# A change to a kernel

A Trainium2 kernel in Tile for eight cores. Each change is traced through the code before it is run; then its result is given, and at the end why.

## The inputs

From the reference program:

~~~python
kernel_name = 'mk_decoder_preln_d1_seqx_r4_25435a'
~~~

The reference program's inputs, by name, type and shape, before any split over the cores:

~~~text
x: bfloat16 [8, 512, 256]
ctx_1024: bfloat16 [8, 64, 256]
L0_attn_Wq: bfloat16 [256, 256]
L0_attn_bq: bfloat16 [256]
L0_attn_Wk: bfloat16 [256, 256]
L0_attn_bk: bfloat16 [256]
L0_attn_Wv: bfloat16 [256, 256]
L0_attn_bv: bfloat16 [256]
L0_attn_Wo: bfloat16 [256, 256]
L0_xattn_ln_gamma: bfloat16 [256]
L0_xattn_ln_beta: bfloat16 [256]
L0_xattn_w_q: bfloat16 [256, 1024]
L0_xattn_w_kv: bfloat16 [256, 2048]
L0_xattn_w_out: bfloat16 [1024, 256]
L0_xattn_b_out: bfloat16 [256]
L0_xattn_gate: bfloat16 [1]
L0_ffn_proj: bfloat16 [256, 16]
L0_ffn_C1: bfloat16 [16, 128]
L0_ffn_Win1: bfloat16 [257, 128]
L0_ffn_Wout1: bfloat16 [1024, 128]
L0_ffn_C2: bfloat16 [16, 128]
L0_ffn_Win2: bfloat16 [1025, 128]
L0_ffn_Wout2: bfloat16 [256, 128]
~~~

## The kernel

This version passes the check below.

~~~python
import numpy as np
import ml_dtypes
import concourse.bass as bass
import concourse.tile as tile
from concourse import mybir
from concourse.kernels.custom_comms.mesh import tile_mesh_allgather_device
BF = mybir.dt.bfloat16
F32 = mybir.dt.float32
AF = mybir.ActivationFunctionType
OP = mybir.AluOpType
AX = mybir.AxisListType
def input_shard_spec():
    b = ("core_a", "core_b", "hbm")
    return {"x": (b, None, None), "ctx_1024": (b, None, None)}
def _consts():
    bf = ml_dtypes.bfloat16
    ident = np.eye(128, dtype=np.float32)
    blk = np.zeros((128, 8, 16), np.float32)
    for hp in range(8):
        blk[:64, hp, 2 * hp] = 1.0
        blk[64:, hp, 2 * hp + 1] = 1.0
    sel = np.zeros((128, 8, 128), np.float32)
    for h in range(16):
        sel[h, h // 2, (h % 2) * 64 : (h % 2) * 64 + 64] = 1.0
    mrow = np.zeros((128, 8), np.float32)
    mrow[127, 0:4] = -4.0e9
    mrow[0, 4:8] = -4.0e9
    cb = np.concatenate([ident, mrow, blk.reshape(128, 128), sel.reshape(128, 1024)], axis=1).astype(bf)
    invk = np.tile(1.0 / np.arange(1, 17, dtype=np.float32), (128, 1))
    kv = np.tile(np.arange(1, 17, dtype=np.float32), (128, 1))
    m32 = np.ones((128, 32), np.float32)
    m32[:, 0] = 0.0
    m32[:, 16] = 0.0
    cf = np.concatenate([invk, kv, m32], axis=1).astype(np.float32)
    return cb, cf
def kernel(tc, ins, outs):
    nc = tc.nc
    V, S, G, T, SP = nc.vector, nc.scalar, nc.gpsimd, nc.tensor, nc.sync
    x_in = ins["x"]
    out = outs[0]
    cb_np, cf_np = _consts()
    cb_d = nc.inline_tensor(cb_np, name="cb_c")
    cf_d = nc.inline_tensor(cf_np, name="cf_c")
    from contextlib import ExitStack
    with ExitStack() as es:
        cp = es.enter_context(tc.tile_pool(name="const", bufs=1))
        wp = es.enter_context(tc.tile_pool(name="work", bufs=2))
        ps = es.enter_context(tc.tile_pool(name="ps", bufs=2, space=bass.MemoryType.PSUM))
        pools = [es.enter_context(tc.tile_pool(name=f"pm{k}", bufs=1, space=bass.MemoryType.PSUM)) for k in range(4)]
        def const(shape, dt, name):
            return cp.tile(shape, dt, name=name)
        def slot():
            return ps.tile([128, 1024], F32, name="slot")
        turn = [0]
        banks = [(1, 2, 3)]
        def misc(shape, dt=F32, k=None):
            if k is None:
                turn[0] += 1
                k = banks[0][turn[0] % len(banks[0])]
            return pools[k].tile(list(shape), dt, name=f"misc{k}")
        x_sb = const([128, 4, 256], BF, "x_sb")
        xv = x_in[0].rearrange("(i p) e -> p i e", p=128)
        cb = const([128, 136 + 128 + 1024], BF, "cb")
        cf = const([128, 64], F32, "cf")
        wqk = const([128, 2, 2, 256], BF, "wqk")
        rows = const([128, 128], BF, "rows")
        rows2 = const([128, 128], BF, "rows2")
        wv = const([128, 2, 256], BF, "wv")
        wo = const([128, 2, 256], BF, "wo")
        bvb = const([128, 256], BF, "bvb")
        ctx = const([64, 256], BF, "ctx")
        wkv = const([128, 2, 2048], BF, "wkv")
        wxq = const([128, 2, 1024], BF, "wxq")
        wxo = const([128, 8, 256], BF, "wxo")
        gb = const([128, 257], BF, "gb")
        proj = const([128, 2, 16], BF, "proj")
        c12 = const([16, 2, 128], BF, "c12")
        win1 = const([128, 2, 128], BF, "win1")
        wout1 = const([128, 8, 128], BF, "wout1")
        win2 = const([128, 8, 128], BF, "win2")
        wout2 = const([128, 2, 128], BF, "wout2")
        wqkT = const([128, 2, 2, 16, 32], BF, "wqkT")
        Vs = const([128, 4, 16, 17], BF, "Vs")
        kvbd = const([128, 2, 8, 128], BF, "kvbd")
        def two(n):
            return ins[n].rearrange("(a p) e -> p a e", p=128)
        V.memset(rows[:], 0.0)
        V.memset(wqkT[:], 0.0)
        V.memset(rows2[:], 0.0)
        V.memset(Vs[:, :, :, 16:17], 1.0)
        qbd = [const([128, 4, 4, 128], BF, f"qbd{k}") for k in range(3)]
        G.memset(qbd[0][:], 0.0)
        rv = rows.rearrange("p (j d) -> p j d", j=4)
        SP.dma_start(out=x_sb[:, 0:2, :], in_=xv[:, 0:2, :])
        S.dma_start(out=cb[:, 0:136], in_=cb_d[:, 0:136])
        SP.dma_start(out=x_sb[:, 2:4, :], in_=xv[:, 2:4, :])
        S.dma_start(out=wqk[:, 1], in_=two("L0_attn_Wk"))
        S.preload_act_table_set("natural_log_exp_and_others")
        SP.dma_start(out=rv[0:4, :, 0:16], in_=ins["L0_attn_bq"].rearrange("(g j d) -> g j d", g=4, j=4))
        SP.dma_start(out=rv[4:8, :, 0:16], in_=ins["L0_attn_bk"].rearrange("(g j d) -> g j d", g=4, j=4))
        SP.dma_start(out=wqk[:, 0], in_=two("L0_attn_Wq"))
        SP.dma_start(out=wv[:], in_=two("L0_attn_Wv"))
        G.dma_start(out=bvb[:], in_=ins["L0_attn_bv"][:].unsqueeze(0).broadcast_to([128, 256]))
        G.dma_start(out=cf[:], in_=cf_d[:, :])
        SP.dma_start(out=wo[:], in_=two("L0_attn_Wo"))
        SP.dma_start(out=ctx[:], in_=ins["ctx_1024"][0])
        SP.dma_start(out=wkv[:], in_=two("L0_xattn_w_kv"))
        SP.dma_start(out=wxq[:], in_=two("L0_xattn_w_q"))
        SP.dma_start(out=wxo[:], in_=two("L0_xattn_w_out"))
        G.memset(qbd[1][:], 0.0)
        G.memset(kvbd[:, 0], 0.0)
        G.memset(kvbd[:, 1], 0.0)
        G.dma_start(out=rows2[0:2, :], in_=ins["L0_xattn_ln_gamma"].rearrange("(a p) -> a p", a=2))
        G.dma_start(out=rows2[2:4, :], in_=ins["L0_xattn_ln_beta"].rearrange("(a p) -> a p", a=2))
        G.dma_start(out=rows2[4:5, :], in_=ins["L0_ffn_Win1"][256:257, :])
        G.dma_start(out=rows2[5:6, :], in_=ins["L0_ffn_Win2"][1024:1025, :])
        G.dma_start(out=gb[:, 0:256], in_=ins["L0_xattn_b_out"][:].unsqueeze(0).broadcast_to([128, 256]))
        G.dma_start(out=gb[:, 256:257], in_=ins["L0_xattn_gate"][:].unsqueeze(0).broadcast_to([128, 1]))
        G.dma_start(out=cb[:, 136:], in_=cb_d[:, 136:])
        G.memset(qbd[2][:], 0.0)
        SP.dma_start(out=proj[:], in_=two("L0_ffn_proj"))
        SP.dma_start(out=c12[:, 0, :], in_=ins["L0_ffn_C1"][:, :])
        SP.dma_start(out=c12[:, 1, :], in_=ins["L0_ffn_C2"][:, :])
        SP.dma_start(out=win1[:], in_=ins["L0_ffn_Win1"][0:256, :].rearrange("(a p) r -> p a r", p=128))
        SP.dma_start(out=wout1[:], in_=two("L0_ffn_Wout1"))
        SP.dma_start(out=win2[:], in_=ins["L0_ffn_Win2"][0:1024, :].rearrange("(a p) r -> p a r", p=128))
        SP.dma_start(out=wout2[:], in_=two("L0_ffn_Wout2"))
        ident = cb[:, 0:128]
        mrow = cb[:, 128:136]
        blk = cb[:, 136:264].rearrange("p (a c) -> p a c", a=8)
        sel = cb[:, 264:].rearrange("p (a c) -> p a c", a=8)
        invk = cf[:, 0:16]
        kvec = cf[:, 16:32]
        m32 = cf[:, 32:64]
        _eps = {}
        def epsc(v):
            if v not in _eps:
                t = const([128, 1], F32, f"eps{len(_eps)}")
                V.memset(t[:], v)
                _eps[v] = t
            return _eps[v][:]
        for v in (1e-5, 1e-10, float(-np.log(2.0))):
            epsc(v)
        def stats(src, n, name, eps, scale=1.0, lnb=0.0):
            st = wp.tile([128, n, 6], F32, name=name + "st")
            mv = wp.tile([128, n, 2], F32, name=name + "mv")
            for i, s in enumerate(src):
                V.bn_stats(st[:, i, :], s)
                V.bn_aggr(mv[:, i, :], st[:, i, :])
            lr = wp.tile([128, n], F32, name=name + "lr")
            r = wp.tile([128, n], F32, name=name + "r")
            S.activation(lr[:], mv[:, :, 1], AF.Ln, bias=epsc(eps), scale=scale)
            S.activation(r[:], lr[:], AF.Exp, scale=-0.5, bias=lnb)
            return mv, r
        xnT = const([128, 2, 512], BF, "xnT")
        cols = const([128, 8], F32, "cols")
        ms = tc.manual_schedule(engines={mybir.EngineType.PE, mybir.EngineType.Activation, mybir.EngineType.DVE})
        ms.__enter__()
        def wTp(w, ec, k):
            p = misc([128, 256], BF, k=k)
            for fc in range(2):
                T.transpose(p[:, fc * 128 : fc * 128 + 128], wqk[:, w, fc, ec * 128 : ec * 128 + 128], ident)
            return p
        def wTc(w, ec, p):
            S.copy(wqkT[:, w, ec, :, 0:16], p.rearrange("p (h d) -> p h d", h=16))
        def xnp(h, mv0, r0):
            p = misc([128, 2, 256], BF, k=2 + h)
            for i in range(2):
                xn = wp.tile([128, 256], BF, name="xn", bufs=4)
                V.tensor_scalar(xn[:], x_sb[:, 2 * h + i, :], mv0[:, i, 0:1], r0[:, i : i + 1], op0=OP.subtract, op1=OP.mult)
                for ec in range(2):
                    T.transpose(p[:, ec, i * 128 : i * 128 + 128], xn[:, ec * 128 : ec * 128 + 128], ident)
            return p
        a0 = stats([x_sb[:, i, :] for i in range(2)], 2, "ln0", 1e-5)
        w0 = wTp(1, 0, 0)
        w1 = wTp(1, 1, 1)
        wTc(1, 0, w0)
        a1 = stats([x_sb[:, 2 + i, :] for i in range(2)], 2, "ln0", 1e-5)
        p0 = xnp(0, *a0)
        p1 = xnp(1, *a1)
        wTc(1, 1, w1)
        V.tensor_copy(xnT[:, :, 0:256], p0[:])
        V.tensor_copy(xnT[:, :, 256:512], p1[:])
        w0 = wTp(0, 0, 0)
        w1 = wTp(0, 1, 1)
        wTc(0, 0, w0)
        wTc(0, 1, w1)
        pr = misc([128, 8], BF, k=2)
        T.transpose(pr[:], rows[0:8, :], ident[0:8, 0:8])
        V.tensor_copy(cols[:], pr[:])
        QT = const([128, 4, 4, 128], BF, "QT")
        KT = const([128, 4, 512], BF, "KT")
        def kproj(g, eng):
            p = misc([128, 512])
            for ec in range(2):
                T.matmul(p[:, 0:512], lhsT=wqkT[:, 1, ec, 4 * g : 4 * g + 4, :].rearrange("p h d -> p (h d)"), rhs=xnT[:, ec, :], start=ec == 0, stop=ec == 1)
            if eng == 0:
                S.activation(KT[:, g, :], p[:, 0:512], AF.Identity, bias=cols[:, 4 + g : 5 + g])
            else:
                V.tensor_scalar(KT[:, g, :], p[:, 0:512], cols[:, 4 + g : 5 + g], None, op0=OP.add)
        def qproj(i):
            p = misc([128, 512])
            for g in range(4):
                for ec in range(2):
                    T.matmul(p[:, g * 128 : g * 128 + 128], lhsT=wqkT[:, 0, ec, 4 * g : 4 * g + 4, :].rearrange("p h d -> p (h d)"), rhs=xnT[:, ec, i * 128 : i * 128 + 128], start=ec == 0, stop=ec == 1)
            if i == 0:
                for j in range(4):
                    V.tensor_scalar(qbd[0][32 * j : 32 * j + 32, 0, j, :], p[32 * j : 32 * j + 32, 0:128], cols[32 * j : 32 * j + 32, 0:1], None, op0=OP.add)
            V.tensor_tensor(QT[:, i], p[:, 0:512].rearrange("p (g q) -> p g q", g=4), cols[:, 0:4].unsqueeze(2).broadcast_to([128, 4, 128]), op=OP.add)
            for ga, gb_ in ((1, 2), (2, 4)) if i == 0 else ((0, 4),):
                for j in range(4):
                    G.tensor_copy(qbd[i % 3][32 * j : 32 * j + 32, ga:gb_, j, :], QT[32 * j : 32 * j + 32, i, ga:gb_, :])
        kproj(0, 0)
        qproj(0)
        ms.__exit__(None, None, None)
        def transp4(src, dst):
            p = misc([128, 2, 256], BF)
            for ec in range(2):
                for fc in range(2):
                    T.transpose(p[:, ec, fc * 128 : fc * 128 + 128], src[:, fc, ec * 128 : ec * 128 + 128], ident)
            V.tensor_copy(dst, p[:])
        wvT = const([128, 2, 256], BF, "wvT")
        def vproj():
            transp4(wv, wvT[:])
            for kt in range(4):
                p = misc([128, 256])
                for ec in range(2):
                    T.matmul(p[:], lhsT=xnT[:, ec, kt * 128 : kt * 128 + 128], rhs=wvT[:, ec, :], start=ec == 0, stop=ec == 1)
                V.tensor_tensor(Vs[:, kt, :, 0:16], p.rearrange("p (h d) -> p h d", h=16), bvb.rearrange("p (h d) -> p h d", h=16), op=OP.add)
        atts = {}
        sa_exp = []
        def sa(i):
            att = wp.tile([128, 256], BF, name="att", bufs=4)
            atts[i] = att
            o = misc([128, 16, 17], k=i)
            pend = []
            def pv(g, Ps):
                for j in range(4):
                    for kt in range(4):
                        T.matmul(o[:, 4 * g + j, :], lhsT=Ps[kt // 2][:, kt % 2, j, :], rhs=Vs[:, kt, 4 * g + j, :], start=kt == 0, stop=kt == 3)
                if g == 3:
                    r = wp.tile([128, 16], F32, name="sar")
                    V.reciprocal(r[:], o[:, :, 16])
                    V.tensor_tensor(
                        att.rearrange("p (j d) -> p j d", j=16),
                        o[:, :, 0:16],
                        r[:].unsqueeze(2).broadcast_to([128, 16, 16]),
                        op=OP.mult,
                    )
            for u in range(8):
                g, kh = u // 2, u % 2
                sl = slot()
                for k2 in range(2):
                    kt = 2 * kh + k2
                    mk = 0 if (i == 0 and kt == 3) else 4 if (i == 3 and kt == 0) else None
                    T.matmul(sl[:, k2 * 512 : k2 * 512 + 512], lhsT=KT[:, g, kt * 128 : kt * 128 + 128], rhs=qbd[i % 3][:, g].rearrange("p j q -> p (j q)"), start=True, stop=mk is None)
                    if mk is not None:
                        q = 0 if mk == 0 else 127
                        T.matmul(sl[:, k2 * 512 : k2 * 512 + 512].rearrange("p (j q) -> p j q", j=4)[:, :, q : q + 1], lhsT=ident, rhs=mrow[:, mk : mk + 4], start=False, stop=True)
                P = wp.tile([128, 2, 4, 128], BF, name="P", bufs=6)
                sa_exp.append(S.activation(P.rearrange("p a b c -> p (a b c)"), sl[:], AF.Exp, scale=0.25))
                if kh == 0 and g > 0:
                    pv(g - 1, pend)
                    pend = []
                pend.append(P)
                yield u
            pv(3, pend)
        woT = const([128, 2, 256], BF, "woT")
        Gm = const([128, 2, 1024], BF, "Gm")
        U = const([128, 8, 256], BF, "U")
        wout1T = const([128, 1024], BF, "wout1T")
        wout2T = const([128, 256], BF, "wout2T")
        bt = const([1, 256], BF, "bt")
        ones1 = const([1, 128], BF, "ones1")
        V.memset(ones1[:], 1.0)
        cols2 = const([128, 6], F32, "cols2")
        def precompute():
            transp4(wo, woT[:])
            ctxT = const([128, 2, 64], BF, "ctxT")
            p = misc([128, 2, 64], BF)
            for ec in range(2):
                T.transpose(p[:, ec, :], ctx[:, ec * 128 : ec * 128 + 128], ident[0:64, 0:64])
            V.tensor_copy(ctxT[:], p[:])
            yield
            for w in range(2):
                p = misc([128, 8, 64])
                for hp in range(8):
                    for ec in range(2):
                        T.matmul(p[:, hp, :], lhsT=wkv[:, ec, w * 1024 + hp * 128 : w * 1024 + hp * 128 + 128], rhs=ctxT[:, ec, :], start=ec == 0, stop=ec == 1)
                for a in range(2):
                    V.tensor_copy(kvbd[64 * a : 64 * a + 64, w, :, 64 * a : 64 * a + 64], p[64 * a : 64 * a + 64])
                yield
            wxqT = const([128, 8, 256], BF, "wxqT")
            for q in range(2):
                p = misc([128, 4, 256], BF)
                for h4 in range(4):
                    for ec in range(2):
                        hp = 4 * q + h4
                        T.transpose(p[:, h4, ec * 128 : ec * 128 + 128], wxq[:, ec, hp * 128 : hp * 128 + 128], ident)
                V.tensor_copy(wxqT[:, 4 * q : 4 * q + 4, :], p[:])
            yield
            for ec in range(2):
                for q in range(2):
                    p = misc([128, 4, 128])
                    for h4 in range(4):
                        hp = 4 * q + h4
                        T.matmul(p[:, h4, :], lhsT=wxqT[:, hp, ec * 128 : ec * 128 + 128], rhs=kvbd[:, 0, hp, :], start=True, stop=True)
                    V.tensor_copy(Gm[:, ec, q * 512 : q * 512 + 512], p.rearrange("p a b -> p (a b)"))
                yield
            e2 = const([128, 1], F32, "e2")
            th = const([128, 1], F32, "th")
            with tc.issue_after(sa_exp[-1].ins):
                S.activation(e2[:], gb[:, 256:257], AF.Exp, scale=2.0)
            V.tensor_scalar(e2[:], e2[:], 1.0, None, op0=OP.add)
            V.reciprocal(e2[:], e2[:])
            V.tensor_scalar(th[:], e2[:], -2.0, 1.0, op0=OP.mult, op1=OP.add)
            G.tensor_scalar(bt[:], gb[0:1, 0:256], th[0:1, :], None, op0=OP.mult)
            for q in range(4):
                p = misc([128, 2, 256])
                for h2 in range(2):
                    T.matmul(p[:, h2, :], lhsT=kvbd[:, 1, 2 * q + h2, :], rhs=wxo[:, 2 * q + h2, :], start=True, stop=True)
                V.tensor_scalar(U[:, 2 * q : 2 * q + 2, :], p[:], th[:], None, op0=OP.mult)
                if q % 2:
                    yield
            pr = misc([128, 6], BF)
            T.transpose(pr[:], rows2[0:6, :], ident[0:6, 0:6])
            V.tensor_copy(cols2[:], pr[:])
            p = misc([128, 8, 128], BF)
            for o8 in range(8):
                T.transpose(p[:, o8, :], wout1[:, o8, :], ident)
            V.tensor_copy(wout1T[:], p.rearrange("p a b -> p (a b)"))
            p = misc([128, 2, 128], BF)
            for o2 in range(2):
                T.transpose(p[:, o2, :], wout2[:, o2, :], ident)
            V.tensor_copy(wout2T[:], p.rearrange("p a b -> p (a b)"))
            yield
        def ln_T(k, src, eps, scale, dst, name, affine, keep=None):
            mv, r = stats([src[:]], 1, name, eps, scale)
            if keep is not None:
                (S.copy if k == 3 else V.tensor_copy)(keep[:], src[:])
            z = wp.tile([128, 256], BF, name=name + "z")
            V.tensor_scalar(z[:], src[:], mv[:, 0, 0:1], r[:, 0:1], op0=OP.subtract, op1=OP.mult)
            p = misc([128, 2, 128], BF, k=k)
            for ec in range(2):
                T.transpose(p[:, ec, :], z[:, ec * 128 : ec * 128 + 128], ident)
            if affine:
                for ec in range(2):
                    V.tensor_scalar(dst[:, ec, :], p[:, ec, :], cols2[:, ec : 1 + ec], cols2[:, 2 + ec : 3 + ec], op0=OP.mult, op1=OP.add)
            else:
                V.tensor_copy(dst[:], p[:])
        last_act = {}
        rT_inst = {}
        res = {}
        def xa(i, att):
            p = misc([128, 2, 128], BF, k=i)
            for fc in range(2):
                T.transpose(p[:, fc, :], att[:, fc * 128 : fc * 128 + 128], ident)
            attT = wp.tile([128, 2, 128], BF, name="attT")
            V.tensor_copy(attT[:], p[:])
            def x1_mm(y, start, stop):
                T.matmul(y[:], lhsT=ident, rhs=x_sb[:, i, :], start=start, stop=False)
                for fc in range(2):
                    T.matmul(y[:], lhsT=attT[:, fc, :], rhs=woT[:, fc, :], start=False, stop=stop and fc == 1)
            x1 = misc([128, 256], k=i)
            x1_mm(x1, True, True)
            x2T = wp.tile([128, 2, 128], BF, name="x2T")
            ln_T(i, x1, 1e-10, 1.0 + 1e-5, x2T, "l1", True)
            px = wp.tile([128, 8, 128], BF, name="px")
            n = 8 if i == 3 else 4
            for h0 in range(0, 8, n):
                s = slot() if i == 3 else misc([128, 512], k=i)
                for h4 in range(n):
                    hp = h0 + h4
                    for ec in range(2):
                        T.matmul(s[:, h4 * 128 : h4 * 128 + 128], lhsT=Gm[:, ec, hp * 128 : hp * 128 + 128], rhs=x2T[:, ec, :], start=ec == 0, stop=ec == 1)
                S.activation(px[:, h0 : h0 + n, :].rearrange("p a b -> p (a b)"), s[:], AF.Exp, scale=0.125)
            den = misc([16, 128], k=i)
            for hp in range(8):
                T.matmul(den[:], lhsT=blk[:, hp, :], rhs=px[:, hp, :], start=hp == 0, stop=hp == 7)
            ld = wp.tile([16, 128], F32, name="ld")
            rT = wp.tile([16, 128], BF, name="rT")
            S.activation(ld[:], den[:], AF.Ln)
            rT_inst[i] = S.activation(rT[:], ld[:], AF.Exp, scale=-1.0)
            if i == 3:
                yield
            pn = wp.tile([128, 8, 128], BF, name="pn")
            for h0 in range(0, 8, n):
                rb = (slot() if i == 3 else misc([128, 512], k=i)).rearrange("p (a b) -> p a b", b=128)
                for h4 in range(n):
                    T.matmul(rb[:, h4, :], lhsT=sel[0:16, h0 + h4, :], rhs=rT[:], start=True, stop=True)
                V.tensor_tensor(pn[:, h0 : h0 + n, :], px[:, h0 : h0 + n, :], rb[:], op=OP.mult)
            x2p = misc([128, 256], k=i)
            x1_mm(x2p, True, False)
            T.matmul(x2p[:], lhsT=ones1[:], rhs=bt[:], start=False, stop=False)
            for hp in range(8):
                T.matmul(x2p[:], lhsT=pn[:, hp, :], rhs=U[:, hp, :], start=False, stop=hp == 7)
            xfT = wp.tile([128, 2, 128], BF, name="xfT", bufs=4)
            x2 = wp.tile([128, 256], F32, name="x2", bufs=4)
            ln_T(i, x2p, 1e-5, 1.0, xfT, "l2", False, x2)
            gt_ = misc([128, 512], k=i)
            lg = gt_[:, 0:16]
            zw = gt_[:, 16:144]
            for ec in range(2):
                T.matmul(lg, lhsT=xfT[:, ec, :], rhs=proj[:, ec, :], start=ec == 0, stop=ec == 1)
            for ec in range(2):
                T.matmul(zw, lhsT=win1[:, ec, :], rhs=xfT[:, ec, :], start=ec == 0, stop=ec == 1)
            st = wp.tile([128, 6], F32, name="gst")
            mv = wp.tile([128, 2], F32, name="gmv")
            V.bn_stats(st[:], lg)
            V.bn_aggr(mv[:], st[:])
            lr = wp.tile([128, 1], F32, name="glr")
            rh = wp.tile([128, 1], F32, name="grh")
            S.activation(lr[:], mv[:, 1:2], AF.Ln, bias=epsc(1e-5))
            S.activation(rh[:], lr[:], AF.Exp, scale=-0.5, bias=epsc(float(-np.log(2.0))))
            so = wp.tile([128, 16], F32, name="so")
            tmp = wp.tile([128, 16], F32, name="gtmp")
            V.max(so[:, 0:8], lg)
            V.match_replace(tmp[:], so[:, 0:8], lg, -3.0e38)
            V.max(so[:, 8:16], tmp[:])
            zws = wp.tile([128, 128], F32, name="zws")
            V.tensor_scalar(zws[:], zw, cols2[:, 4:5], None, op0=OP.add)
            zz = wp.tile([128, 32], F32, name="zz")
            zu = wp.tile([128, 16], F32, name="zu")
            V.tensor_scalar(zz[:, 0:16], so[:], so[:, 0:1], rh[:], op0=OP.subtract, op1=OP.mult)
            V.tensor_scalar(zu[:], lg, so[:, 0:1], rh[:], op0=OP.subtract, op1=OP.mult)
            V.tensor_tensor(zz[:, 16:32], zz[:, 0:16], zz[:, 0:16], op=OP.mult)
            cs = wp.tile([128, 32], F32, name="cs")
            V.tensor_tensor_scan(cs[:], m32, zz[:], 0.0, op0=OP.mult, op1=OP.add)
            mean = wp.tile([128, 16], F32, name="mean")
            V.tensor_tensor(mean[:], cs[:, 0:16], invk, op=OP.mult)
            t = wp.tile([128, 16], F32, name="gt")
            V.tensor_tensor(t[:], cs[:, 0:16], mean[:], op=OP.mult)
            V.scalar_tensor_tensor(t[:], t[:], 1.0, cs[:, 16:32], op0=OP.add, op1=OP.subtract)
            dl = wp.tile([128, 16], F32, name="dl")
            V.scalar_tensor_tensor(dl[:], t[:], 0.0, invk, op0=OP.max, op1=OP.mult)
            dc = wp.tile([128, 16], F32, name="dc")
            V.tensor_scalar(dc[:], dl[:], 1e-18, None, op0=OP.max)
            S.activation(dc[:], dc[:], AF.Ln)
            sq = wp.tile([128, 16], F32, name="sq")
            last_act[i] = S.activation(sq[:], dc[:], AF.Exp, scale=0.5)
            w = wp.tile([128, 16], F32, name="gw")
            V.tensor_tensor(w[:], mean[:], zz[:, 0:16], op=OP.subtract)
            V.tensor_tensor(w[:], w[:], w[:], op=OP.mult)
            cnt = wp.tile([128, 1], F32, name="cnt")
            V.scalar_tensor_tensor(t[:], w[:], 0.0, dl[:], op0=OP.add, op1=OP.is_le, accum_out=cnt[:])
            tau = wp.tile([128, 16], F32, name="tau")
            V.tensor_tensor(tau[:], mean[:], sq[:], op=OP.subtract)
            ts = wp.tile([128, 1], F32, name="ts")
            V.scalar_tensor_tensor(w[:], kvec, cnt[:], tau[:], op0=OP.is_equal, op1=OP.mult, accum_out=ts[:])
            V.tensor_scalar(zu[:], zu[:], ts[:], 0.0, op0=OP.subtract, op1=OP.max)
            ap = wp.tile([128, 16], BF, name="ap")
            V.tensor_tensor(ap[:], zu[:], zu[:], op=OP.mult)
            pt = gt_[:, 400:464].bitcast(BF)[0:16, :]
            T.transpose(pt, ap[:], ident)
            aT = wp.tile([16, 128], BF, name="aT")
            V.tensor_copy(aT[:], pt)
            for k in range(2):
                T.matmul(gt_[:, 144 + 128 * k : 272 + 128 * k], lhsT=c12[:, k, :], rhs=aT[:], start=True, stop=True)
            z1 = wp.tile([128, 128], BF, name="z1", bufs=4)
            V.tensor_tensor(z1[:], gt_[:, 144:272], zws[:], op=OP.mult)
            g2s = wp.tile([128, 128], F32, name="g2s", bufs=4)
            V.tensor_copy(g2s[:], gt_[:, 272:400])
            res[i] = (x2, z1, g2s)
            yield
        gelu_inst = {}
        mine = const([128, 4, 256], BF, "mine")
        def ffn(i, x2, z1, g2s):
            hs = wp.tile([128, 8, 128], BF, name="hs")
            h = slot()
            for oc in range(8):
                T.matmul(h[:, oc * 128 : oc * 128 + 128], lhsT=wout1T[:, oc * 128 : oc * 128 + 128], rhs=z1[:], start=True, stop=True)
            gelu_inst[i] = S.activation(hs.rearrange("p a b -> p (a b)"), h[:], AF.Gelu)
            z2p = misc([128, 128], k=i)
            for oc in range(8):
                T.matmul(z2p[:], lhsT=win2[:, oc, :], rhs=hs[:, oc, :], start=oc == 0, stop=oc == 7)
            z2 = wp.tile([128, 128], BF, name="z2")
            V.scalar_tensor_tensor(z2[:], z2p[:], cols2[:, 5:6], g2s[:], op0=OP.add, op1=OP.mult)
            op = misc([128, 256], k=i)
            T.matmul(op[:], lhsT=z2[:], rhs=wout2T[:], start=True, stop=True)
            V.tensor_tensor(mine[:, i, :], op[:], x2[:], op=OP.add)
        pre = precompute()
        for u in sa(0):
            if u == 0:
                banks[0] = (1, 2, 3)
                kproj(1, 0)
                vproj()
            if u in (1, 3):
                kproj(2 + u // 2, 1)
            if u == 3:
                banks[0] = (2, 3)
            if u == 2:
                qproj(1)
            if u == 7:
                qproj(2)
            if u >= 2:
                next(pre, None)
        for _ in pre:
            pass
        def run(g):
            for _ in g:
                pass
        run(xa(0, atts[0]))
        for i in range(1, 4):
            for u in sa(i):
                if u == 0 and i == 1:
                    qproj(3)
            if i < 3:
                run(xa(i, atts[i]))
        every = const([128, 4, 8, 256], BF, "every")
        run(xa(3, atts[3]))
        with tc.issue_after(last_act[3].ins):
            for i in range(4):
                ffn(i, *res[i])
        with tc.collective(replica_groups=[list(range(8))], shared_outs=[every[:, i] for i in range(4)], sems=4) as cc:
            for i in range(4):
                cc.remote_dma_broadcast_einops(every[:, i], mine[:, i], remote_sem=cc.sems[i], repeat="R p f -> S p R f")
            for i in range(4):
                cc.wait_inc(cc.sems[i], 16, acquire=[every[:, i]])
        for i in range(4):
            ov = out[:, i * 128 : i * 128 + 128, :].rearrange("r p e -> p r e")
            SP.dma_start(out=ov[:, 0:4], in_=every[:, i, 0:4])
            SP.dma_start(out=ov[:, 4:8], in_=every[:, i, 4:8])
~~~

## The check

Each version is built for the chip and then run in the instruction-level simulator with its race detector on. The run must end, and the outputs must be finite and agree with the reference within bounds. A version can fail by a data race, a semaphore race, a deadlock, NaN or inf, wrong values, a read of memory that it has not written, or a refusal by the build. The simulator fills memory that was never written with NaN and refuses most reads of bytes that still belong to an earlier tile. Tile gives a tile its slot at its first write; tiles of one tag take their slots in the order in which the code first writes them, while other ready work may be reordered; a deadlock over slots is found when the kernel is built. The race detector takes semaphore waits and drains, with what follows from them, as order. Queue order serves between TensorE's matmuls and transposes, except in the row-tile case below; on another engine it does not order a compute instruction's write after an earlier compute instruction's read, whatever the distance. It also counts as data races, when nothing orders them, two engines on one PSUM bank and 32-partition quadrant, reads included; two matmuls from different row tiles of one tiling mode into one bank and quadrant; and two Pool instructions in which different Q7 cores both read or both write the same 16 partitions, the cores being counted from each operand's start partition. A wait on an engine's compute instruction covers its earlier compute instructions. Most reads of SBUF or PSUM bytes last written under another tensor's name are refused, padding included.

## Change 1, to the kernel above

~~~diff
--- before.py
+++ after.py
@@ -44,7 +44,7 @@
     from contextlib import ExitStack
     with ExitStack() as es:
         cp = es.enter_context(tc.tile_pool(name="const", bufs=1))
-        wp = es.enter_context(tc.tile_pool(name="work", bufs=2))
+        wp = es.enter_context(tc.tile_pool(name="work", bufs=4))
         ps = es.enter_context(tc.tile_pool(name="ps", bufs=2, space=bass.MemoryType.PSUM))
         pools = [es.enter_context(tc.tile_pool(name=f"pm{k}", bufs=1, space=bass.MemoryType.PSUM)) for k in range(4)]
         def const(shape, dt, name):
@@ -198,21 +198,28 @@
                 S.activation(KT[:, g, :], p[:, 0:512], AF.Identity, bias=cols[:, 4 + g : 5 + g])
             else:
                 V.tensor_scalar(KT[:, g, :], p[:, 0:512], cols[:, 4 + g : 5 + g], None, op0=OP.add)
-        def qproj(i):
-            p = misc([128, 512])
+        def qproj(i, defer=False, k=None):
+            p = misc([128, 512], k=k)
             for g in range(4):
                 for ec in range(2):
                     T.matmul(p[:, g * 128 : g * 128 + 128], lhsT=wqkT[:, 0, ec, 4 * g : 4 * g + 4, :].rearrange("p h d -> p (h d)"), rhs=xnT[:, ec, i * 128 : i * 128 + 128], start=ec == 0, stop=ec == 1)
+            def rest():
+                V.tensor_tensor(QT[:, i], p[:, 0:512].rearrange("p (g q) -> p g q", g=4), cols[:, 0:4].unsqueeze(2).broadcast_to([128, 4, 128]), op=OP.add)
+                for ga, gb_ in ((1, 2), (2, 4)) if i == 0 else ((0, 4),):
+                    for j in range(4):
+                        G.tensor_copy(qbd[i % 3][32 * j : 32 * j + 32, ga:gb_, j, :], QT[32 * j : 32 * j + 32, i, ga:gb_, :])
             if i == 0:
                 for j in range(4):
                     V.tensor_scalar(qbd[0][32 * j : 32 * j + 32, 0, j, :], p[32 * j : 32 * j + 32, 0:128], cols[32 * j : 32 * j + 32, 0:1], None, op0=OP.add)
-            V.tensor_tensor(QT[:, i], p[:, 0:512].rearrange("p (g q) -> p g q", g=4), cols[:, 0:4].unsqueeze(2).broadcast_to([128, 4, 128]), op=OP.add)
-            for ga, gb_ in ((1, 2), (2, 4)) if i == 0 else ((0, 4),):
-                for j in range(4):
-                    G.tensor_copy(qbd[i % 3][32 * j : 32 * j + 32, ga:gb_, j, :], QT[32 * j : 32 * j + 32, i, ga:gb_, :])
+            if defer:
+                return rest
+            rest()
+        def qproj_at(i):
+            qproj(i, k=3)
         kproj(0, 0)
-        qproj(0)
-        ms.__exit__(None, None, None)
+        qproj_mm = qproj(0, defer=True)
+        kproj(1, 1)
+        qproj_mm()
         def transp4(src, dst):
             p = misc([128, 2, 256], BF)
             for ec in range(2):
@@ -220,33 +227,21 @@
                     T.transpose(p[:, ec, fc * 128 : fc * 128 + 128], src[:, fc, ec * 128 : ec * 128 + 128], ident)
             V.tensor_copy(dst, p[:])
         wvT = const([128, 2, 256], BF, "wvT")
-        def vproj():
-            transp4(wv, wvT[:])
-            for kt in range(4):
-                p = misc([128, 256])
-                for ec in range(2):
-                    T.matmul(p[:], lhsT=xnT[:, ec, kt * 128 : kt * 128 + 128], rhs=wvT[:, ec, :], start=ec == 0, stop=ec == 1)
-                V.tensor_tensor(Vs[:, kt, :, 0:16], p.rearrange("p (h d) -> p h d", h=16), bvb.rearrange("p (h d) -> p h d", h=16), op=OP.add)
+        def vproj(kt):
+            p = misc([128, 256])
+            for ec in range(2):
+                T.matmul(p[:], lhsT=xnT[:, ec, kt * 128 : kt * 128 + 128], rhs=wvT[:, ec, :], start=ec == 0, stop=ec == 1)
+            V.tensor_tensor(Vs[:, kt, :, 0:16], p.rearrange("p (h d) -> p h d", h=16), bvb.rearrange("p (h d) -> p h d", h=16), op=OP.add)
         atts = {}
-        sa_exp = []
         def sa(i):
             att = wp.tile([128, 256], BF, name="att", bufs=4)
             atts[i] = att
             o = misc([128, 16, 17], k=i)
-            pend = []
-            def pv(g, Ps):
-                for j in range(4):
+            def pv(g, Ps, hs_):
+                for j in hs_:
                     for kt in range(4):
                         T.matmul(o[:, 4 * g + j, :], lhsT=Ps[kt // 2][:, kt % 2, j, :], rhs=Vs[:, kt, 4 * g + j, :], start=kt == 0, stop=kt == 3)
-                if g == 3:
-                    r = wp.tile([128, 16], F32, name="sar")
-                    V.reciprocal(r[:], o[:, :, 16])
-                    V.tensor_tensor(
-                        att.rearrange("p (j d) -> p j d", j=16),
-                        o[:, :, 0:16],
-                        r[:].unsqueeze(2).broadcast_to([128, 16, 16]),
-                        op=OP.mult,
-                    )
+            Ps = {}
             for u in range(8):
                 g, kh = u // 2, u % 2
                 sl = slot()
@@ -258,13 +253,23 @@
                         q = 0 if mk == 0 else 127
                         T.matmul(sl[:, k2 * 512 : k2 * 512 + 512].rearrange("p (j q) -> p j q", j=4)[:, :, q : q + 1], lhsT=ident, rhs=mrow[:, mk : mk + 4], start=False, stop=True)
                 P = wp.tile([128, 2, 4, 128], BF, name="P", bufs=6)
-                sa_exp.append(S.activation(P.rearrange("p a b c -> p (a b c)"), sl[:], AF.Exp, scale=0.25))
-                if kh == 0 and g > 0:
-                    pv(g - 1, pend)
-                    pend = []
-                pend.append(P)
+                S.activation(P.rearrange("p a b c -> p (a b c)"), sl[:], AF.Exp, scale=0.25)
+                Ps.setdefault(g, []).append(P)
+                if g > 0:
+                    pv(g - 1, Ps[g - 1], (0, 1) if kh == 0 else (2, 3))
                 yield u
-            pv(3, pend)
+            def finish():
+                pv(3, Ps[3], range(4))
+                r = wp.tile([128, 16], F32, name="sar")
+                V.reciprocal(r[:], o[:, :, 16])
+                V.tensor_tensor(
+                    att.rearrange("p (j d) -> p j d", j=16),
+                    o[:, :, 0:16],
+                    r[:].unsqueeze(2).broadcast_to([128, 16, 16]),
+                    op=OP.mult,
+                )
+            sa_fin[i] = finish
+        sa_fin = {}
         woT = const([128, 2, 256], BF, "woT")
         Gm = const([128, 2, 1024], BF, "Gm")
         U = const([128, 8, 256], BF, "U")
@@ -275,7 +280,6 @@
         V.memset(ones1[:], 1.0)
         cols2 = const([128, 6], F32, "cols2")
         def precompute():
-            transp4(wo, woT[:])
             ctxT = const([128, 2, 64], BF, "ctxT")
             p = misc([128, 2, 64], BF)
             for ec in range(2):
@@ -298,6 +302,11 @@
                         hp = 4 * q + h4
                         T.transpose(p[:, h4, ec * 128 : ec * 128 + 128], wxq[:, ec, hp * 128 : hp * 128 + 128], ident)
                 V.tensor_copy(wxqT[:, 4 * q : 4 * q + 4, :], p[:])
+                yield
+            transp4(wo, woT[:])
+            pr = misc([128, 6], BF)
+            T.transpose(pr[:], rows2[0:6, :], ident[0:6, 0:6])
+            V.tensor_copy(cols2[:], pr[:])
             yield
             for ec in range(2):
                 for q in range(2):
@@ -306,12 +315,11 @@
                         hp = 4 * q + h4
                         T.matmul(p[:, h4, :], lhsT=wxqT[:, hp, ec * 128 : ec * 128 + 128], rhs=kvbd[:, 0, hp, :], start=True, stop=True)
                     V.tensor_copy(Gm[:, ec, q * 512 : q * 512 + 512], p.rearrange("p a b -> p (a b)"))
-                yield
+                    yield
             e2 = const([128, 1], F32, "e2")
             th = const([128, 1], F32, "th")
-            with tc.issue_after(sa_exp[-1].ins):
-                S.activation(e2[:], gb[:, 256:257], AF.Exp, scale=2.0)
-            V.tensor_scalar(e2[:], e2[:], 1.0, None, op0=OP.add)
+            S.activation(e2[:], gb[:, 256:257], AF.Exp, scale=2.0)
+            G.tensor_scalar(e2[:], e2[:], 1.0, None, op0=OP.add)
             V.reciprocal(e2[:], e2[:])
             V.tensor_scalar(th[:], e2[:], -2.0, 1.0, op0=OP.mult, op1=OP.add)
             G.tensor_scalar(bt[:], gb[0:1, 0:256], th[0:1, :], None, op0=OP.mult)
@@ -320,51 +328,73 @@
                 for h2 in range(2):
                     T.matmul(p[:, h2, :], lhsT=kvbd[:, 1, 2 * q + h2, :], rhs=wxo[:, 2 * q + h2, :], start=True, stop=True)
                 V.tensor_scalar(U[:, 2 * q : 2 * q + 2, :], p[:], th[:], None, op0=OP.mult)
-                if q % 2:
-                    yield
-            pr = misc([128, 6], BF)
-            T.transpose(pr[:], rows2[0:6, :], ident[0:6, 0:6])
-            V.tensor_copy(cols2[:], pr[:])
+                yield
             p = misc([128, 8, 128], BF)
             for o8 in range(8):
                 T.transpose(p[:, o8, :], wout1[:, o8, :], ident)
             V.tensor_copy(wout1T[:], p.rearrange("p a b -> p (a b)"))
+            yield
             p = misc([128, 2, 128], BF)
             for o2 in range(2):
                 T.transpose(p[:, o2, :], wout2[:, o2, :], ident)
             V.tensor_copy(wout2T[:], p.rearrange("p a b -> p (a b)"))
             yield
-        def ln_T(k, src, eps, scale, dst, name, affine, keep=None):
-            mv, r = stats([src[:]], 1, name, eps, scale)
-            if keep is not None:
-                (S.copy if k == 3 else V.tensor_copy)(keep[:], src[:])
+        def bn(src, name):
+            st = wp.tile([128, 6], F32, name=name + "st")
+            mv = wp.tile([128, 2], F32, name=name + "mv")
+            V.bn_stats(st[:], src)
+            V.bn_aggr(mv[:], st[:])
+            return mv
+        def rstd(mv, name, eps, scale=1.0, bias=0.0):
+            lr = wp.tile([128, 1], F32, name=name + "lr")
+            r = wp.tile([128, 1], F32, name=name + "r")
+            S.activation(lr[:], mv[:, 1:2], AF.Ln, bias=epsc(eps), scale=scale)
+            S.activation(r[:], lr[:], AF.Exp, scale=-0.5, bias=bias)
+            return r
+        def ln_apply(act, src, mv, r, name):
             z = wp.tile([128, 256], BF, name=name + "z")
-            V.tensor_scalar(z[:], src[:], mv[:, 0, 0:1], r[:, 0:1], op0=OP.subtract, op1=OP.mult)
-            p = misc([128, 2, 128], BF, k=k)
-            for ec in range(2):
-                T.transpose(p[:, ec, :], z[:, ec * 128 : ec * 128 + 128], ident)
-            if affine:
-                for ec in range(2):
-                    V.tensor_scalar(dst[:, ec, :], p[:, ec, :], cols2[:, ec : 1 + ec], cols2[:, 2 + ec : 3 + ec], op0=OP.mult, op1=OP.add)
+            if act:
+                nmr = wp.tile([128, 1], F32, name=name + "nmr")
+                V.tensor_scalar(nmr[:], mv[:, 0:1], r[:], -1.0, op0=OP.mult, op1=OP.mult)
+                S.activation(z[:], src, AF.Identity, bias=nmr[:], scale=r[:])
             else:
-                V.tensor_copy(dst[:], p[:])
-        last_act = {}
-        rT_inst = {}
+                V.tensor_scalar(z[:], src, mv[:, 0:1], r[:], op0=OP.subtract, op1=OP.mult)
+            return z
+        def evac(act, dst, src):
+            (S.copy if act else V.tensor_copy)(dst, src)
         res = {}
-        def xa(i, att):
+        mine = const([128, 4, 256], BF, "mine")
+        def xa(i):
+            att = atts[i]
+            act1 = i == 3
+            act2 = i >= 2
             p = misc([128, 2, 128], BF, k=i)
             for fc in range(2):
                 T.transpose(p[:, fc, :], att[:, fc * 128 : fc * 128 + 128], ident)
             attT = wp.tile([128, 2, 128], BF, name="attT")
-            V.tensor_copy(attT[:], p[:])
+            evac(act1, attT[:], p[:])
+            yield
             def x1_mm(y, start, stop):
                 T.matmul(y[:], lhsT=ident, rhs=x_sb[:, i, :], start=start, stop=False)
                 for fc in range(2):
                     T.matmul(y[:], lhsT=attT[:, fc, :], rhs=woT[:, fc, :], start=False, stop=stop and fc == 1)
             x1 = misc([128, 256], k=i)
             x1_mm(x1, True, True)
+            mv = bn(x1[:], "l1")
+            yield
+            r = rstd(mv, "l1", 1e-10, 1.0 + 1e-5)
+            z = ln_apply(act1, x1[:], mv, r, "l1")
+            yield
+            p = misc([128, 2, 128], BF, k=i)
+            for ec in range(2):
+                T.transpose(p[:, ec, :], z[:, ec * 128 : ec * 128 + 128], ident)
             x2T = wp.tile([128, 2, 128], BF, name="x2T")
-            ln_T(i, x1, 1e-10, 1.0 + 1e-5, x2T, "l1", True)
+            for ec in range(2):
+                if act1:
+                    S.activation(x2T[:, ec, :], p[:, ec, :], AF.Identity, bias=cols2[:, 2 + ec : 3 + ec], scale=cols2[:, ec : 1 + ec])
+                else:
+                    V.tensor_scalar(x2T[:, ec, :], p[:, ec, :], cols2[:, ec : 1 + ec], cols2[:, 2 + ec : 3 + ec], op0=OP.mult, op1=OP.add)
+            yield
             px = wp.tile([128, 8, 128], BF, name="px")
             n = 8 if i == 3 else 4
             for h0 in range(0, 8, n):
@@ -374,51 +404,60 @@
                     for ec in range(2):
                         T.matmul(s[:, h4 * 128 : h4 * 128 + 128], lhsT=Gm[:, ec, hp * 128 : hp * 128 + 128], rhs=x2T[:, ec, :], start=ec == 0, stop=ec == 1)
                 S.activation(px[:, h0 : h0 + n, :].rearrange("p a b -> p (a b)"), s[:], AF.Exp, scale=0.125)
+                yield
             den = misc([16, 128], k=i)
             for hp in range(8):
                 T.matmul(den[:], lhsT=blk[:, hp, :], rhs=px[:, hp, :], start=hp == 0, stop=hp == 7)
             ld = wp.tile([16, 128], F32, name="ld")
             rT = wp.tile([16, 128], BF, name="rT")
             S.activation(ld[:], den[:], AF.Ln)
-            rT_inst[i] = S.activation(rT[:], ld[:], AF.Exp, scale=-1.0)
-            if i == 3:
-                yield
+            S.activation(rT[:], ld[:], AF.Exp, scale=-1.0)
+            yield
             pn = wp.tile([128, 8, 128], BF, name="pn")
             for h0 in range(0, 8, n):
                 rb = (slot() if i == 3 else misc([128, 512], k=i)).rearrange("p (a b) -> p a b", b=128)
                 for h4 in range(n):
                     T.matmul(rb[:, h4, :], lhsT=sel[0:16, h0 + h4, :], rhs=rT[:], start=True, stop=True)
                 V.tensor_tensor(pn[:, h0 : h0 + n, :], px[:, h0 : h0 + n, :], rb[:], op=OP.mult)
+                yield
             x2p = misc([128, 256], k=i)
             x1_mm(x2p, True, False)
             T.matmul(x2p[:], lhsT=ones1[:], rhs=bt[:], start=False, stop=False)
             for hp in range(8):
                 T.matmul(x2p[:], lhsT=pn[:, hp, :], rhs=U[:, hp, :], start=False, stop=hp == 7)
+            mv = bn(x2p[:], "l2")
+            yield
+            r = rstd(mv, "l2", 1e-5)
+            x2 = wp.tile([128, 256], F32, name="x2", bufs=4)
+            z = ln_apply(act2, x2p[:], mv, r, "l2")
+            evac(act2, x2[:], x2p[:])
+            yield
+            p = misc([128, 2, 128], BF, k=i)
+            for ec in range(2):
+                T.transpose(p[:, ec, :], z[:, ec * 128 : ec * 128 + 128], ident)
             xfT = wp.tile([128, 2, 128], BF, name="xfT", bufs=4)
-            x2 = wp.tile([128, 256], F32, name="x2", bufs=4)
-            ln_T(i, x2p, 1e-5, 1.0, xfT, "l2", False, x2)
-            gt_ = misc([128, 512], k=i)
-            lg = gt_[:, 0:16]
-            zw = gt_[:, 16:144]
+            evac(act2, xfT[:], p[:])
+            yield
+            gp = misc([128, 512], k=i)
+            lg = gp[:, 0:16]
+            zw = gp[:, 16:144]
             for ec in range(2):
                 T.matmul(lg, lhsT=xfT[:, ec, :], rhs=proj[:, ec, :], start=ec == 0, stop=ec == 1)
             for ec in range(2):
                 T.matmul(zw, lhsT=win1[:, ec, :], rhs=xfT[:, ec, :], start=ec == 0, stop=ec == 1)
-            st = wp.tile([128, 6], F32, name="gst")
-            mv = wp.tile([128, 2], F32, name="gmv")
-            V.bn_stats(st[:], lg)
-            V.bn_aggr(mv[:], st[:])
-            lr = wp.tile([128, 1], F32, name="glr")
-            rh = wp.tile([128, 1], F32, name="grh")
-            S.activation(lr[:], mv[:, 1:2], AF.Ln, bias=epsc(1e-5))
-            S.activation(rh[:], lr[:], AF.Exp, scale=-0.5, bias=epsc(float(-np.log(2.0))))
+            mv = bn(lg, "g")
             so = wp.tile([128, 16], F32, name="so")
             tmp = wp.tile([128, 16], F32, name="gtmp")
             V.max(so[:, 0:8], lg)
             V.match_replace(tmp[:], so[:, 0:8], lg, -3.0e38)
             V.max(so[:, 8:16], tmp[:])
+            rh = rstd(mv, "g", 1e-5, 1.0, epsc(float(-np.log(2.0))))
             zws = wp.tile([128, 128], F32, name="zws")
-            V.tensor_scalar(zws[:], zw, cols2[:, 4:5], None, op0=OP.add)
+            if act2:
+                S.activation(zws[:], zw, AF.Identity, bias=cols2[:, 4:5])
+            else:
+                V.tensor_scalar(zws[:], zw, cols2[:, 4:5], None, op0=OP.add)
+            yield
             zz = wp.tile([128, 32], F32, name="zz")
             zu = wp.tile([128, 16], F32, name="zu")
             V.tensor_scalar(zz[:, 0:16], so[:], so[:, 0:1], rh[:], op0=OP.subtract, op1=OP.mult)
@@ -429,20 +468,23 @@
             mean = wp.tile([128, 16], F32, name="mean")
             V.tensor_tensor(mean[:], cs[:, 0:16], invk, op=OP.mult)
             t = wp.tile([128, 16], F32, name="gt")
+            w = wp.tile([128, 16], F32, name="gw")
+            E = V if i == 3 else G
             V.tensor_tensor(t[:], cs[:, 0:16], mean[:], op=OP.mult)
+            E.tensor_tensor(w[:], mean[:], zz[:, 0:16], op=OP.subtract)
             V.scalar_tensor_tensor(t[:], t[:], 1.0, cs[:, 16:32], op0=OP.add, op1=OP.subtract)
+            E.tensor_tensor(w[:], w[:], w[:], op=OP.mult)
             dl = wp.tile([128, 16], F32, name="dl")
             V.scalar_tensor_tensor(dl[:], t[:], 0.0, invk, op0=OP.max, op1=OP.mult)
             dc = wp.tile([128, 16], F32, name="dc")
             V.tensor_scalar(dc[:], dl[:], 1e-18, None, op0=OP.max)
+            cnt = wp.tile([128, 1], F32, name="cnt")
+            V.scalar_tensor_tensor(t[:], w[:], 0.0, dl[:], op0=OP.add, op1=OP.is_le, accum_out=cnt[:])
+            yield
             S.activation(dc[:], dc[:], AF.Ln)
             sq = wp.tile([128, 16], F32, name="sq")
-            last_act[i] = S.activation(sq[:], dc[:], AF.Exp, scale=0.5)
-            w = wp.tile([128, 16], F32, name="gw")
-            V.tensor_tensor(w[:], mean[:], zz[:, 0:16], op=OP.subtract)
-            V.tensor_tensor(w[:], w[:], w[:], op=OP.mult)
-            cnt = wp.tile([128, 1], F32, name="cnt")
-            V.scalar_tensor_tensor(t[:], w[:], 0.0, dl[:], op0=OP.add, op1=OP.is_le, accum_out=cnt[:])
+            S.activation(sq[:], dc[:], AF.Exp, scale=0.5)
+            yield
             tau = wp.tile([128, 16], F32, name="tau")
             V.tensor_tensor(tau[:], mean[:], sq[:], op=OP.subtract)
             ts = wp.tile([128, 1], F32, name="ts")
@@ -450,67 +492,98 @@
             V.tensor_scalar(zu[:], zu[:], ts[:], 0.0, op0=OP.subtract, op1=OP.max)
             ap = wp.tile([128, 16], BF, name="ap")
             V.tensor_tensor(ap[:], zu[:], zu[:], op=OP.mult)
-            pt = gt_[:, 400:464].bitcast(BF)[0:16, :]
+            yield
+            pt = gp[:, 400:464].bitcast(BF)[0:16, :]
             T.transpose(pt, ap[:], ident)
             aT = wp.tile([16, 128], BF, name="aT")
-            V.tensor_copy(aT[:], pt)
+            evac(act2, aT[:], pt)
+            yield
             for k in range(2):
-                T.matmul(gt_[:, 144 + 128 * k : 272 + 128 * k], lhsT=c12[:, k, :], rhs=aT[:], start=True, stop=True)
+                T.matmul(gp[:, 144 + 128 * k : 272 + 128 * k], lhsT=c12[:, k, :], rhs=aT[:], start=True, stop=True)
             z1 = wp.tile([128, 128], BF, name="z1", bufs=4)
-            V.tensor_tensor(z1[:], gt_[:, 144:272], zws[:], op=OP.mult)
+            V.tensor_tensor(z1[:], gp[:, 144:272], zws[:], op=OP.mult)
             g2s = wp.tile([128, 128], F32, name="g2s", bufs=4)
-            V.tensor_copy(g2s[:], gt_[:, 272:400])
+            evac(act2, g2s[:], gp[:, 272:400])
             res[i] = (x2, z1, g2s)
             yield
-        gelu_inst = {}
-        mine = const([128, 4, 256], BF, "mine")
-        def ffn(i, x2, z1, g2s):
+        def ffn(i):
+            x2, z1, g2s = res[i]
             hs = wp.tile([128, 8, 128], BF, name="hs")
-            h = slot()
-            for oc in range(8):
-                T.matmul(h[:, oc * 128 : oc * 128 + 128], lhsT=wout1T[:, oc * 128 : oc * 128 + 128], rhs=z1[:], start=True, stop=True)
-            gelu_inst[i] = S.activation(hs.rearrange("p a b -> p (a b)"), h[:], AF.Gelu)
+            if i == 2:
+                hh = [misc([128, 512], k=q) for q in range(2)]
+                hh = [(0, 4, hh[0][:]), (4, 8, hh[1][:])]
+            else:
+                hh = [(0, 8, slot()[:])]
+            for a, b, h in hh:
+                for oc in range(a, b):
+                    T.matmul(h[:, (oc - a) * 128 : (oc - a) * 128 + 128], lhsT=wout1T[:, oc * 128 : oc * 128 + 128], rhs=z1[:], start=True, stop=True)
+            yield
+            for a, b, h in hh:
+                S.activation(hs[:, a:b, :].rearrange("p a b -> p (a b)"), h, AF.Gelu)
+            yield
             z2p = misc([128, 128], k=i)
             for oc in range(8):
                 T.matmul(z2p[:], lhsT=win2[:, oc, :], rhs=hs[:, oc, :], start=oc == 0, stop=oc == 7)
             z2 = wp.tile([128, 128], BF, name="z2")
             V.scalar_tensor_tensor(z2[:], z2p[:], cols2[:, 5:6], g2s[:], op0=OP.add, op1=OP.mult)
+            yield
             op = misc([128, 256], k=i)
             T.matmul(op[:], lhsT=z2[:], rhs=wout2T[:], start=True, stop=True)
             V.tensor_tensor(mine[:, i, :], op[:], x2[:], op=OP.add)
-        pre = precompute()
-        for u in sa(0):
-            if u == 0:
-                banks[0] = (1, 2, 3)
-                kproj(1, 0)
-                vproj()
-            if u in (1, 3):
-                kproj(2 + u // 2, 1)
-            if u == 3:
-                banks[0] = (2, 3)
-            if u == 2:
-                qproj(1)
-            if u == 7:
-                qproj(2)
-            if u >= 2:
-                next(pre, None)
-        for _ in pre:
-            pass
-        def run(g):
-            for _ in g:
-                pass
-        run(xa(0, atts[0]))
-        for i in range(1, 4):
+            yield
+        bg = []
+        def advance(n=1):
+            for g in list(bg):
+                for _ in range(n):
+                    if next(g, "end") == "end":
+                        bg.remove(g)
+                        break
+        def startup():
+            banks[0] = (1, 2, 3)
+            transp4(wv, wvT[:])
+            vproj(0)
+            vproj(1)
+            yield
+            vproj(2)
+            vproj(3)
+            yield
+            kproj(2, 1)
+            yield
+            kproj(3, 1)
+            yield
+            qproj(1)
+            yield
+            banks[0] = (2, 3)
+            yield from precompute()
+        bg.append(startup())
+        for i in range(4):
             for u in sa(i):
-                if u == 0 and i == 1:
-                    qproj(3)
-            if i < 3:
-                run(xa(i, atts[i]))
+                if u == 0 and i > 0:
+                    sa_fin[i - 1]()
+                    bg.append(xa(i - 1))
+                if u == 4 and i in (1, 2):
+                    qproj_at(i + 1)
+                advance(1)
+                if i == 0 and u >= 4:
+                    advance(1)
+        sa_fin[3]()
+        bg.append(xa(3))
+        while bg:
+            advance()
+        fs = [ffn(i) for i in range(4)]
+        for f in fs[:3]:
+            next(f)
+        for f in fs[:3]:
+            next(f)
+        next(fs[3])
+        next(fs[0])
+        next(fs[3])
+        next(fs[0])
+        for f in fs[1:]:
+            next(f)
+            next(f)
+        ms.__exit__(None, None, None)
         every = const([128, 4, 8, 256], BF, "every")
-        run(xa(3, atts[3]))
-        with tc.issue_after(last_act[3].ins):
-            for i in range(4):
-                ffn(i, *res[i])
         with tc.collective(replica_groups=[list(range(8))], shared_outs=[every[:, i] for i in range(4)], sems=4) as cc:
             for i in range(4):
                 cc.remote_dma_broadcast_einops(every[:, i], mine[:, i], remote_sem=cc.sems[i], repeat="R p f -> S p R f")
~~~

### Trace

1. Hunks, in order.
- `wp` goes to `bufs=4`.
- `qproj` gains `defer` and `k`; `qproj_at` uses bank `misc3`; `kproj(1, 1)` moves into the prologue; `ms.__exit__` moves to after the ffn calls.
- `vproj` takes one `kt`.
- `sa` splits `pv` into head pairs and defers the last group to `sa_fin[i]`.
- `precompute` is reordered with more yields; `e2` loses `issue_after` and its add goes to Pool.
- `ln_T` becomes `bn`/`rstd`/`ln_apply`/`evac`. `xa` becomes a many-step generator, with some evacuations on ScalarE and `w` on Pool for i<3.
- `ffn` is split into four steps; i=2 uses `misc0`/`misc1`.
- The driver becomes `bg` and `advance`.

2. Space. Only `wp` grows. `px`, `pn` and `hs` become 8 KiB each per partition, `P` stays at 12 KiB, and the other work tags add roughly 30 KiB. Constants come to about 105 KiB, `every` (16 KiB) included. The total is near 175 KiB against about 208 KiB usable, so no byte sum is needed. PSUM: 2 slots of 2 banks plus 4 `misc` banks make 8, unchanged.

3. Do producers precede consumers in traced order? `startup` has 5 yields of its own. `precompute` has ctxT 1, kv 2, wxq 2, wo/cols2 1, Gm 4, U 4, wout1T 1, wout2T 1, which is 16; 21 steps in all. `sa(0)` gives 4 + 4·2 = 12 steps, `sa(1)` gives 8, and step 21 comes at `sa(2)` u=0.
- Vs: `vproj(2)`, `vproj(3)` run in step 2, after u=1; the first `pv(0, …)` is at u=2.
- KT: g=1 is written in the prologue. g=2 is step 3 (u=2), read at u=4; g=3 is step 4 (u=3), read at u=6.
- `qbd[1]` comes from step 5, read in `sa(1)`. `qbd[2]` is written at `sa(1)` u=4 and `qbd[0]` again at `sa(2)` u=4, each before the `sa` that reads it.

4. `xa(0)` starts at `sa(1)` u=0, after `startup` in the `bg` list. `woT` and `cols2` are step 11, already done. Gm ends at step 15, `sa(1)` u=2; the first `px` matmul is xa step 5, u=4. U and `bt` end at step 19, u=6; `x2p` is xa step 10, at `sa(2)` u=1. `wout1T` and `wout2T` precede every ffn. No read comes ahead of its writer.

5. Can an in-order engine wait on a slot whose last reader is traced later? The `misc` tags have one buffer each, so each bank is followed.
- Prologue: `kproj(0)` takes turn 1, bank 2; the deferred `qproj(0)` takes bank 3 and stays open across `kproj(1, 1)`, which takes bank 1. No clash.
- Bank 0: `o` of `sa(0)` is first written at u=2 and last read in `sa_fin[0]`; only then does `xa(0)` write its first tile there. `startup` never picks bank 0.
- Bank 1: `startup` leaves it after step 5, since `banks[0] = (2, 3)` follows. `o` of `sa(1)` is first written at `sa(1)` u=2.
- Bank 2: step 21 is at `sa(2)` u=0; `o` of `sa(2)` is first written at u=2, although its `tile()` call is earlier. The slot goes with the first write, so the order holds by two units.
- Bank 3: `qproj_at(3)` at `sa(2)` u=4 finishes before `o` of `sa(3)` at u=2.
- Within one `xa`, each tile's last reader precedes the next write: for `x2p`, `evac(act2, x2[:], x2p[:])` comes before the transposes into `p`.

6. ffn slots. f0 and f1 take both `slot` buffers; f2 takes `misc0` and `misc1`, free since every `xa` has drained. All three Gelu calls are traced before `next(fs[3])`, which reuses f0's slot, and before f0's `z2p` in `misc0` and f1's in `misc1`. f0 gets four nexts in total; f1, f2 and f3 get two and then two more. All `mine` rows are written.

7. SBUF tags. Three `xa` generators overlap, and each writes a tag once, four tiles in all: four buffers never make a wait. The names `gst`, `gmv`, `glr`, `gr` do not collide with `gt`, `gw`, `gtmp`. `P` has 6 buffers: tile 8 (first of `sa(1)`) replaces tile 2, whose last reader is `pv(1, …)` at u=5. Tiles 6 and 7, read in `sa_fin[0]`, are still held. No cycle.

8. Are new operands legal and PSUM engine pairs ordered? `E.tensor_tensor(w[:], mean[:], zz[:, 0:16], …)` on Pool touches SBUF only, as does `G.tensor_scalar(e2…)`. `S.activation(… Identity, bias=nmr[:], scale=r[:])` uses per-partition operands, which the Trainium skill's ScalarE page gives for scale and bias. ScalarE now reads `gp` (`zws`, `g2s`) beside VectorE reads (`lg`, `z1`) in the same bank. The PSUM page counts even two reads there as a collision. They are accesses to one tile, and Tile serializes any two-engine pair on one bank within a tensor.

9. Pool pairs: `w` is written and then squared with both operands starting at partition 0, so each Q7 core stays on its own partitions; `bt` reads row 0 of `gb` and `th`, not `e2`. The qbd memset followed by copies at 32j does cross cores; the pair writes one tile, a tracked dependence. `qproj_at(3)` overwrites `qbd[0]` after PE reads and VectorE writes of that same tile, also tracked.

10. Values. `nmr` = mean·r·(−1) and ACT gives x·r + nmr, the same normalisation. x2T on ACT uses gamma as scale and beta as bias. `rstd` keeps 1e-10 with 1+1e-5, and the gate keeps bias −ln 2. Moving `w` earlier still leaves it reading `mean` and the first half of `zz`, both complete by then. `pv` covers heads 0–1 then 2–3, and `finish` all four heads of g=3, before the reciprocal. Gelu follows every Exp/Ln in ACT order.

11. Control flow: `sa_fin[i] = finish` runs when the `for` exhausts the generator, before the next `sa`'s u=0 calls it. `sa_exp`, `last_act` and `issue_after` have no remaining readers.

12. Weighing: no certain fault appears. The riskiest access is `o` of `sa(2)` sharing bank 2 with the tail of `precompute`; it is closed by the step count, since step 21 comes at u=0 and `pv` first writes at u=2. Next are the ScalarE and VectorE reads of `gp`, closed by Tile's bank tracking within a tensor. The forecast is a pass.

Verdict before the run: it passes the check (chance of passing: 83 in 100).

### Result

The version passed the check.

## Why change 1 passed

A near version read memory that it had not written, or went out of bounds:

~~~text
concourse.bass_interp.WorkerFailure: Worker process crashed during simulation: 1 (exit code 1), 2 (exit code 1), 3 (exit code 1), 4 (exit code 1), 5 (exit code 1), 6 (exit code 1), 7 (exit code 1), 8 (exit code 1)
Worker 1 raised RuntimeError: Attempt to read data for sbuf tensor Vs_136 (id: 27) accessed memory that's partially uninitialized
(The other workers' errors are in this exception's `raised`, and on stderr.)
~~~

From that version to this one:

~~~diff
--- before.py
+++ after.py
@@ -542,11 +542,11 @@
             banks[0] = (1, 2, 3)
             transp4(wv, wvT[:])
-            yield
             vproj(0)
             vproj(1)
             yield
-            kproj(2, 1)
             vproj(2)
             vproj(3)
+            yield
+            kproj(2, 1)
             yield
             kproj(3, 1)
~~~

The easiest break is `Vs`. `pv(0, …)` is first traced inside `sa(0)` at u=2, before that unit's `yield u`, and its loop `for kt in range(4)` reads all four `Vs[:, kt, …]`. A `startup` step runs only after a yield. So every `vproj` must lie in the steps run after u=0 and u=1. Here `vproj(0)`, `vproj(1)` are step 1 and `vproj(2)`, `vproj(3)` step 2, ahead of `kproj(2, 1)`; no advance is spare.

In the near version the `yield` after `transp4(wv, wvT[:])` pushed `vproj(0)`, `vproj(1)` to step 2, and `vproj(2)`, `vproj(3)` followed `kproj(2, 1)` in step 3, after u=2. `pv(0, …)` was then traced before the value columns of key tiles 2 and 3 had a writer, so no dependence could make it wait. The message names `Vs_136` as "partially uninitialized". That fits: `V.memset(Vs[:, :, :, 16:17], 1.0)` and the first two tiles were written, the value columns of the other two not yet.

`kproj(2, 1)` lies in step 3 in both versions, which is in time: `KT` group 2 is read at u=4. The deciding rule, that a read takes only writers traced before it, follows from Tile's tracking; the refusal of unwritten bytes is the check's own and shows in the message.

On a chip. No chip run of this version is shown, and a pass in the simulator leaves that open.

The trace in hindsight. The forecast was right. Step 3 decided it: `vproj(2)`, `vproj(3)` in step 2 after u=1, first `pv` at u=2. Recounting gives the same 21 `startup` steps, 12 of them in `sa(0)`, and the same positions for Gm, U and bank 2.

Step 12 misranks: "The riskiest access is `o` of `sa(2)`". By the trace's own counts that has a spare advance (after u=1 of `sa(2)`), while `Vs` has none; the near version failed on `Vs`. Step 6 miscounts in "All three Gelu calls": f2 makes two, so four calls in three steps come before `next(fs[3])`; the order it states holds. The other steps recount correctly; the space total in step 2 is an estimate. The result settles the doubts on slots, and those on the ScalarE and VectorE reads of `gp` and the Pool `w` for the simulator only.

To carry over. When a kernel hands background work to generators advanced once per unit, number the yields and check that every writer of the bytes a unit reads is traced in a step before that unit, moved yields included.
